# A change to a kernel

A Trainium2 kernel in raw Bass. Each change is traced through the code before it is run; then its result is given, and at the end why.

## The inputs

From the reference program:

~~~python
kernel_name = 'mk_macaron_d1_jaxref_r8_3f3598'
~~~

The reference program's inputs, by name, type and shape:

~~~text
L0_attn_x: float32 [2, 1024, 128]
L0_attn_q_w1: float32 [128, 128]
L0_attn_q_b1: float32 [128]
L0_attn_q_w2: float32 [128, 128]
L0_attn_q_b2: float32 [128]
L0_attn_k_w1: float32 [128, 128]
L0_attn_k_b1: float32 [128]
L0_attn_k_w2: float32 [128, 128]
L0_attn_k_b2: float32 [128]
L0_attn_v_w: float32 [128, 128]
L0_attn_v_b: float32 [128]
L0_attn_g_w: float32 [128, 128]
L0_attn_g_b: float32 [128]
L0_attn_p_w: float32 [128, 128]
L0_attn_p_b: float32 [128]
L0_ffn_cn_w1: float32 [128, 128]
L0_ffn_cn_b1: float32 [128]
L0_ffn_cn_w2: float32 [128, 64]
L0_ffn_cn_b2: float32 [64]
L0_ffn_cn_w3: float32 [64, 32]
L0_ffn_cn_b3: float32 [32]
L0_ffn_cn_w4: float32 [32, 1]
L0_ffn_cn_b4: float32 [1]
L0_ffn_gc_w1: float32 [128, 64]
L0_ffn_gc_b1: float32 [64]
L0_ffn_gc_w2: float32 [64, 32]
L0_ffn_gc_b2: float32 [32]
L0_ffn_gc_w3: float32 [32, 1]
L0_ffn_gc_b3: float32 [1]
L0_ffn_adaptive_range: float32 [1]
~~~

## The kernel

This version passes the check below. Parts that the changes do not touch are left out, as marked.

~~~python
import concourse.bass as bass
import concourse.mybir as mybir
from concourse.alu_op_type import AluOpType as ALU
from contextlib import ExitStack
B, N, D, H = 2, 1024, 128, 16
HD = D // H
SLOTS = B * N // D
T = N // SLOTS
GROUPS, GS = 4, SLOTS // 4
GW = GS * D
CYCLES = 3
ITEMS = CYCLES * GROUPS
SCALE = HD ** -0.5
EPS = 1e-5
EXP_TOP = 2.0 ** 60
BASE_COUPLING = 0.1
EARLY = dict(ident=(0, 128), w1=(128, 256), w1t=(256, 384), vec=(384, 400), sel=(400, 402))
NET = dict(w2=(0, 64), w3=(64, 128), w4=(128, 132), gc1=(132, 196), gc2=(196, 228), gc3=(228, 229))
ATT = dict(q1=(0, 128), k1=(128, 256), v=(256, 384), g=(384, 512), q2=(512, 640), k2=(640, 768),
           p=(768, 896), mask=(896, 1024), ones=(1024, 1152))
C1, C2, PROD, SUM, AB2, TURN2, BASE, DIR, PART, AB3 = 0, 1, 2, 3, 4, 6, 8, 10, 12, 14
VEC = dict(b1=0, b2=1, b3=2, q1=3, k1=4, v=5, b4=6, gc1=7, gc2=8, gc3=9, range=10)
ROWS = dict(g=0, q2=1, k2=2, p=3)
def width(table):
    return max(end for _, end in table.values())
def build(nc, x, early, net, att, rows, out):
    f32, bf16 = mybir.dt.float32, mybir.dt.bfloat16
    ACT = mybir.ActivationFunctionType
    scratch = nc.dram_tensor("x_mid_scratch", (B * N, D), f32).ap()
    with ExitStack() as ctx:
        def sb(name, shape, dt=f32):
            return ctx.enter_context(nc.sbuf_tensor(name, shape, dt))
        def sem(name):
            return ctx.enter_context(nc.semaphore(name))
# ... lines 35 to 38 left out
        def E(name):
            return early_sb[:, EARLY[name][0]:EARLY[name][1]]
        def W(name, parts=128):
            return net_sb[0:parts, NET[name][0]:NET[name][1]]
        def A(name):
            return att_sb[:, ATT[name][0]:ATT[name][1]]
        def vec(name, parts=128):
            at = EARLY["vec"][0] + VEC[name]
            return early_sb[0:parts, at:at + 1]
        ident = E("ident")
# ... lines 49 to 59 left out
        x_in = sb("x_in", [128, SLOTS, D])
# ... lines 61 to 63 left out
        ln = sb("ln", [128, SLOTS, D])
# ... lines 65 to 72 left out
        small = sb("small", [128, 3 * GROUPS, 4, GS])
# ... lines 74 to 76 left out
        tf = sb("tf", [128, 2 * ITEMS, GS])
        coef = sb("coef", [128, 2, 16, GROUPS, GS])
# ... lines 79 to 82 left out
        h1k = sb("h1k", [128, B, SLOTS, T])
        vT = sb("vT", [128, B, SLOTS, T])
        gate = sb("gate", [128, SLOTS, D])
        qk = sb("qk", [128, 8, GS, D])
        am = sb("am", [128, B, D])
        ai = sb("ai", [128, B, D])
        zr = sb("zr", [128, B, D])
        zi = sb("zi", [128, B, D])
        mix = sb("mix", [128, B, D])
        og = sb("og", [128, H, SLOTS, HD])
        ogT = sb("ogT", [128, H, D])
        bank = [ctx.enter_context(nc.psum_tensor(f"bank{i}", [128, 512], f32)) for i in range(8)]
        trans_ps = bank[0:2]
# ... lines 96 to 98 left out
        x_loaded = [sem(f"x_loaded{g}") for g in range(GROUPS)]
        early_loaded, net_loaded, att_loaded, rows_loaded = (
            sem(n) for n in ("early_loaded", "net_loaded", "att_loaded", "rows_loaded"))
        x_mid_stored, x_att_loaded, out_stored = (sem(n) for n in ("x_mid_stored", "x_att_loaded", "out_stored"))
        ones_ready, consts_ready, signs_ready, bias_rows_ready, pool_step, dve_step = (
            sem(n) for n in ("ones_ready", "consts_ready", "signs_ready", "bias_rows_ready", "pool_step", "dve_step"))
        alpha_ready, terms_ready, straight_ready = (sem(n) for n in ("alpha_ready", "terms_ready", "straight_ready"))
        stats_ready, moments_ready, rstd_ready, ln_ready, tln_ready = (
            sem(n) for n in ("stats_ready", "moments_ready", "rstd_ready", "ln_ready", "tln_ready"))
        trans_done, trans_read, pq_done, pq_read = (
            sem(n) for n in ("trans_done", "trans_read", "pq_done", "pq_read"))
        coupling_ready, rot_ready, finish_coef_ready, twisted_ready = (
            sem(n) for n in ("coupling_ready", "rot_ready", "finish_coef_ready", "twisted_ready"))
        pre_ready, l2_done, gelu2_done, l3_done, gelu3_done, l4_done, tanh_done = (
            sem(n) for n in ("pre_ready", "l2_done", "gelu2_done", "l3_done", "gelu3_done", "l4_done", "tanh_done"))
        gf_pe, gf_act, x_mid_ready, x_out_ready = (sem(n) for n in ("gf_pe", "gf_act", "x_mid_ready", "x_out_ready"))
        proj1_done, proj1_read, qk_done, exp_done, clamp_done, log_done, soft_done = (
            sem(n) for n in ("proj1_done", "proj1_read", "qk_done", "exp_done", "clamp_done", "log_done",
                             "soft_done"))
        a_done, am_ready, zsum_done, mix_ready, mixed_done, og_ready, proj_done, x_att_ready = (
            sem(n) for n in ("a_done", "am_ready", "zsum_done", "mix_ready", "mixed_done", "og_ready",
                             "proj_done", "x_att_ready"))
        def use_ln(f, g):
            return 24 * f + (0, 1, 3, 5)[g]
        def use_pre(f, s):
            return 24 * f + ((2, 4, 6, 7)[s] if s < GROUPS else GROUPS + s)
        def use_ln_att(g):
            return 16 + g
        def use_og(hg):
            return 20 + hg
        LN_SRC = [x_in, x_mid, x_att]
        def group(t, g):
            return t[:, GS * g:GS * g + GS]
        block = ctx.enter_context(nc.Block())
        @block.sync
        def _(sp):
            x_v = x.rearrange("(p s) f -> p s f", p=128)
            for g in range(GROUPS):
                sp.dma_start(group(x_in, g), x_v[:, GS * g:GS * g + GS, :]).then_inc(x_loaded[g], 16)
            sp.dma_start(rows_sb[:, :], rows).then_inc(rows_loaded, 16)
            sp.dma_start(att_sb[:, :], att).then_inc(att_loaded, 16)
# ... lines 140 to 155 left out
        def _(pool):
            steps = [0]
            def then(ins):
                steps[0] += 1
                ins.then_inc(pool_step, 1)
                pool.wait_ge(pool_step, steps[0])
            def rstd(n):
                mv, o = moments[:, n], small[:, n]
                pool.wait_ge(moments_ready, n + 1)
                nc.gpsimd.tensor_scalar(o[:, 0], mv[:, :, 0], -1.0, 0.0, ALU.mult, ALU.add)
                then(nc.gpsimd.tensor_scalar(o[:, 1], mv[:, :, 1], 1.0, EPS, ALU.mult, ALU.add))
                then(nc.gpsimd.tensor_tensor(o[:, 2], o[:, 1], minus_half[:, :], ALU.pow))
                nc.gpsimd.tensor_tensor(o[:, 3], o[:, 2], o[:, 0], ALU.mult).then_inc(rstd_ready, 1)
            def rotate(f, g):
                pool.wait_ge(coupling_ready, 2 * GROUPS * f + g + 1)
                for j in range(GS):
                    at = GS * g + j
                    last = nc.gpsimd.tensor_scalar(rot[:, at], pq[:, at, 0], coef[:, f, C1, g, j:j + 1],
                                                   -1.0, ALU.mult, ALU.mult)
                then(last)
                nc.gpsimd.tensor_tensor(group(rot, g), group(rot, g), group(pq, g)[:, :, 1],
                                        ALU.add).then_inc(rot_ready, 1)
            def finish_terms(f):
                def rows(first, count=1):
                    return coef[:, f, first:first + count].rearrange("p r g j -> p r (g j)")
                pool.wait_ge(coupling_ready, 2 * GROUPS * (f + 1))
                pool.wait_ge(alpha_ready, f + 1)
                nc.gpsimd.tensor_tensor(rows(PROD), rows(C1), rows(C2), ALU.mult)
                then(nc.gpsimd.tensor_tensor(rows(SUM), rows(C1), rows(C2), ALU.add))
                for row, src, by, plus in ((AB2, PROD, -0.5, 0.5), (AB2 + 1, SUM, 0.5, 0.0),
                                           (TURN2, SUM, -0.5, 0.0), (TURN2 + 1, PROD, -0.5, 0.5)):
                    last = nc.gpsimd.tensor_scalar(rows(row), rows(src), by, plus, ALU.mult, ALU.add)
                then(last)
                nc.gpsimd.tensor_scalar(rows(DIR, 2), rows(TURN2, 2), range_03, 0.0, ALU.mult, ALU.add)
                then(nc.gpsimd.tensor_scalar(rows(BASE, 2), rows(TURN2, 2), alpha[:, f:f + 1], 0.0,
                                             ALU.mult, ALU.add))
                nc.gpsimd.tensor_tensor(rows(BASE, 2), rows(BASE, 2), rows(AB2, 2),
                                        ALU.add).then_inc(terms_ready, 1)
            def scale_twisted(f, g):
                pool.wait_ge(tln_ready, GROUPS * f + g + 1)
                pool.wait_ge(finish_coef_ready, GROUPS * f + g + 1)
                for j in range(GS):
                    t = tln[:, GS * g + j]
                    last = nc.gpsimd.tensor_scalar(t, t, coef[:, f, AB3 + 1, g, j:j + 1], 0.0,
                                                   ALU.mult, ALU.add)
                last.then_inc(twisted_ready, 1)
# ... lines 202 to 204 left out
            for g in range(GROUPS):
                rstd(g)
            pool.wait_ge(rows_loaded, 16)
            pool.wait_ge(early_loaded, 16)
            then(nc.gpsimd.tensor_copy(row_hi[:, :], rows_sb[:, :]))
            then(nc.gpsimd.tensor_tensor(row_rest[:, :], rows_sb[:, :], row_hi[:, :], ALU.subtract))
# ... lines 211 to 215 left out
            then(nc.gpsimd.tensor_scalar(row_part[:, :], row_rest[:, :], ident[0:3, 2:3], 0.0, ALU.mult, ALU.add))
            nc.gpsimd.tensor_tensor(bias_rows[0:3, :], row_pick[:, :], row_part[:, :],
                                    ALU.add).then_inc(bias_rows_ready, 1)
            pool.wait_ge(bias_rows_ready, 1)
            for g in range(GROUPS):
                rotate(0, g)
            finish_terms(0)
            scale_twisted(0, 0)
            for g in range(GROUPS):
                if g + 1 < GROUPS:
                    scale_twisted(0, g + 1)
                rstd(GROUPS + g)
            for g in range(GROUPS):
                rstd(2 * GROUPS + g)
            for g in range(GROUPS):
                rotate(1, g)
            finish_terms(1)
            for g in range(GROUPS):
                scale_twisted(1, g)
        @block.scalar
        def _(act):
            act.dma_start(early_sb[:, :], early).then_inc(early_loaded, 16)
            act.dma_start(net_sb[:, :], net).then_inc(net_loaded, 16)
            nc.scalar.preload_act_table_set("gelu_and_others")
            def take_transposed(use, dst, func=ACT.Identity, bias=0.0):
                act.wait_ge(trans_done, use + 1)
                nc.scalar.activation(dst, trans_ps[use % 2][:, :], func, bias=bias).then_inc(trans_read, 1)
            def gelu1(f, s):
                n = ITEMS * f + s
                if n >= 2:
                    act.wait_ge(l2_done, n - 1)
                take_transposed(use_pre(f, s), h1[:, n % 2], ACT.Gelu, vec("b1"))
            def gelu2(f, s):
                n = ITEMS * f + s
                act.wait_ge(l2_done, n + 1)
                if n >= 2:
                    act.wait_ge(l3_done, n - 1)
                nc.scalar.activation(h2[:, n % 2], l2_ps[:, 0:GW // 2], ACT.Gelu,
                                     bias=vec("b2")).then_inc(gelu2_done, 1)
            def gelu3(f, s):
                n = ITEMS * f + s
                act.wait_ge(l3_done, n + 1)
                if n >= 2:
                    act.wait_ge(l4_done, n - 1)
                nc.scalar.activation(h3[:, n % 2], l3_ps[:, 0:GW // 4], ACT.Gelu,
                                     bias=vec("b3")).then_inc(gelu3_done, 1)
            def tanh(f, s):
                n = ITEMS * f + s
                act.wait_ge(l4_done, n + 1)
                nc.scalar.activation(tf[:, n], l4_ps[:, 0:GS], ACT.Tanh, bias=half_b4, scale=0.5
                                     ).then_inc(tanh_done, 1)
            def take_ln(f, g):
                act.wait_ge(trans_done, use_ln(f, g) + 1)
                for b in range(B):
                    src = trans_ps[use_ln(f, g) % 2][:, :].rearrange("p (s b t) -> p b s t", s=GS, b=B)[:, b]
                    dst = lnT[:, GW * g:GW * g + GW].rearrange("p (s b t) -> p b s t", s=GS, b=B)[:, b]
                    last = nc.scalar.activation(dst, src, ACT.Identity, accum_out=token_sum[:, f, g, b:b + 1])
                last.then_inc(trans_read, 1)
            def normalise(n):
                act.wait_ge(rstd_ready, n + 1)
                layer, g = divmod(n, GROUPS)
                act.wait_ge((x_mid_ready, x_att_ready)[layer - 1], g + 1)
                for j in range(GS):
                    last = nc.scalar.activation(ln[:, GS * g + j], LN_SRC[layer][:, GS * g + j], ACT.Identity,
                                                scale=small[:, n, 2, j:j + 1], bias=small[:, n, 3, j:j + 1])
                last.then_inc(ln_ready, 1)
            def twist(f, g):
                src = group(ln, g).rearrange("p s (q e) -> p s q e", q=4)
                dst = group(tln, g).rearrange("p s (q e) -> p s q e", q=4)
                nc.scalar.activation(dst[:, :, 0:4:3], src[:, :, 2:0:-1], ACT.Identity)
                nc.scalar.activation(dst[:, :, 1:3], src[:, :, 3::-3], ACT.Identity,
                                     scale=-1.0).then_inc(tln_ready, 1)
            def context_step(f, k):
                act.wait_ge(gf_pe, 3 * f + k + 1)
                if k == 0:
                    ins = nc.scalar.activation(gf[0:64, f, 2:4], gf_ps[0:64, 8:10], ACT.Gelu, bias=vec("gc1", 64),
                                               scale=1.0 / N)
                elif k == 1:
                    wide = gf_ps[0:32, 16:18].unsqueeze(2).to_broadcast([32, B, T])
                    ins = nc.scalar.activation(g2x[:, f, :].rearrange("p (b t) -> p b t", b=B), wide, ACT.Gelu,
                                               bias=vec("gc2", 32))
                else:
                    ins = nc.scalar.activation(gf[:, f, 6:7], gf_ps[:, 24:25], ACT.Tanh, bias=half_gb3, scale=0.5)
                ins.then_inc(gf_act, 1)
            def ffn(f):
                for g in range(2):
                    if f:
                        normalise(2 * GROUPS + g)
                for g in range(2):
                    take_ln(f, g)
                for k in range(GROUPS):
                    if k >= 1:
                        gelu2(f, k - 1)
                    gelu1(f, k)
                    if k >= 2:
                        tanh(f, k - 2)
                    if k >= 1:
                        gelu3(f, k - 1)
                    if k == 2:
                        context_step(f, 1)
                    if k + 2 < GROUPS:
                        if f:
                            normalise(2 * GROUPS + k + 2)
                        take_ln(f, k + 2)
                    if k in (1, 2):
                        context_step(f, 2 * k - 2)
                gelu1(f, GROUPS)
                for k in range(GROUPS, ITEMS + 2):
                    if k < ITEMS + 1:
                        gelu2(f, k - 1)
                    tanh(f, k - 2)
                    if k + 1 < ITEMS:
                        gelu1(f, k + 1)
                    if k < ITEMS + 1:
                        gelu3(f, k - 1)
                    if GROUPS <= k < 2 * GROUPS:
                        twist(f, k - GROUPS)
            act.wait_ge(early_loaded, 16)
            for dst, src, by in ((half_b4, "b4", 0.5), (half_gb3, "gc3", 0.5), (range_07, "range", 0.7),
                                 (range_03, "range", 0.3)):
                ins = nc.scalar.activation(dst, vec(src), ACT.Identity, scale=by)
            ins.then_inc(consts_ready, 1)
            for p in (0, 96):
# ... lines 339 to 343 left out
            def take_proj1(g, i):
                dst, bias = ((h1q, vec("q1")), (h1k, vec("k1")), (vT, vec("v")), (gate, 0.0))[i]
                act.wait_ge(proj1_done, 4 * g + i + 1)
                if i == 3:
                    d, src = group(dst, g).rearrange("p s e -> p (s e)"), bank[2 + i][:, :]
                else:
                    d = dst[:, :, GS * g:GS * g + GS, :].rearrange("p b s t -> p s b t")
                    src = bank[2 + i][:, :].rearrange("p (s b t) -> p s b t", s=GS, b=B)
                nc.scalar.activation(d, src, ACT.Gelu, bias=bias).then_inc(proj1_read, 1)
# ... lines 353 to 378 left out
        def _(dve):
            steps = [0]
            def then(ins):
                steps[0] += 1
                ins.then_inc(dve_step, 1)
                dve.wait_ge(dve_step, steps[0])
            def bn_stats(n):
                layer, g = divmod(n, GROUPS)
                if layer == 0:
                    dve.wait_ge(x_loaded[g], 16)
                else:
                    dve.wait_ge((x_mid_ready, x_att_ready)[layer - 1], g + 1)
                for j in range(GS):
                    last = nc.vector.bn_stats(stats[:, n, j], LN_SRC[layer][:, GS * g + j])
                last.then_inc(stats_ready, 1)
                dve.wait_ge(stats_ready, n + 1)
                for j in range(GS):
                    last = nc.vector.bn_aggr(moments[:, n, j], stats[:, n, j])
                last.then_inc(moments_ready, 1)
            def normalise(g):
                dve.wait_ge(rstd_ready, g + 1)
                for j in range(GS):
                    last = nc.vector.tensor_scalar(ln[:, GS * g + j], x_in[:, GS * g + j],
                                                   small[:, g, 2, j:j + 1], small[:, g, 3, j:j + 1],
                                                   ALU.mult, ALU.add)
                last.then_inc(ln_ready, 1)
            def take_pq(f, g):
                for half in range(2):
                    dve.wait_ge(pq_done, 2 * (GROUPS * f + g) + half + 1)
                    at = GS * g + 2 * half
                    nc.vector.tensor_copy(pq[:, at:at + 2].rearrange("p s k e -> p (s k e)"),
                                          pq_ps[half][:, :]).then_inc(pq_read, 1)
            def update(f, s):
                cycle, g = divmod(s, GROUPS)
                dve.wait_ge(tanh_done, ITEMS * f + s - GROUPS + 1)
                nc.vector.tensor_scalar(coef[:, f, C1 + cycle - 1, g], tf[:, ITEMS * f + s - GROUPS], range_03,
                                        alpha[:, f:f + 1], ALU.mult, ALU.add).then_inc(coupling_ready, 1)
                dve.wait_ge(coupling_ready, 2 * GROUPS * f + s - GROUPS + 1)
                if cycle == 2:
                    dve.wait_ge(rot_ready, GROUPS * f + g + 1)
                for j in range(GS):
                    at = GS * g + j
                    if cycle == 1:
                        turn, base = pq[:, at, 1], pq[:, at, 0]
                    else:
                        turn, base = rot[:, at], pre[:, at]
                    nc.vector.scalar_tensor_tensor(
                        pre[:, at], turn, coef[:, f, C1 + cycle - 1, g, j:j + 1], base,
                        ALU.mult, ALU.add).then_inc(pre_ready, 1)
            def finish_coef(f, g):
                dve.wait_ge(tanh_done, ITEMS * f + 2 * GROUPS + g + 1)
                dve.wait_ge(terms_ready, f + 1)
                t = tf[:, ITEMS * f + 2 * GROUPS + g].unsqueeze(1).to_broadcast([128, 2, GS])
                then(nc.vector.tensor_tensor(coef[:, f, PART:PART + 2, g], coef[:, f, DIR:DIR + 2, g], t,
                                             ALU.mult))
                nc.vector.tensor_tensor(coef[:, f, AB3:AB3 + 2, g], coef[:, f, PART:PART + 2, g],
                                        coef[:, f, BASE:BASE + 2, g], ALU.add).then_inc(finish_coef_ready, 1)
            def finish_straight(f, g):
                src, dst = ((x_in, x_mid), (x_att, x_out))[f]
                dve.wait_ge(finish_coef_ready, GROUPS * f + g + 1)
                for j in range(GS):
                    at = GS * g + j
                    last = nc.vector.scalar_tensor_tensor(
                        dst[:, at], ln[:, at], coef[:, f, AB3, g, j:j + 1], src[:, at], ALU.mult, ALU.add)
                last.then_inc(straight_ready, 1)
            def finish_twisted(f, g):
                dst = (x_mid, x_out)[f]
                dve.wait_ge(straight_ready, GROUPS * f + g + 1)
                dve.wait_ge(twisted_ready, GROUPS * f + g + 1)
                nc.vector.tensor_tensor(group(dst, g), group(dst, g), group(tln, g),
                                        ALU.add).then_inc((x_mid_ready, x_out_ready)[f], 1)
            def ffn_cycles(f):
                dve.wait_ge(consts_ready, 1)
                dve.wait_ge(gf_act, 3 * f + 3)
                nc.vector.tensor_scalar(alpha[:, f:f + 1], gf[:, f, 6:7], range_07, BASE_COUPLING,
                                        ALU.mult, ALU.add).then_inc(alpha_ready, 1)
                dve.wait_ge(alpha_ready, f + 1)
                for s in range(GROUPS, ITEMS):
                    update(f, s)
                finish_coef(f, 0)
                finish_straight(f, 0)
                for g in range(GROUPS):
                    if g + 1 < GROUPS:
                        finish_coef(f, g + 1)
                        finish_straight(f, g + 1)
                    finish_twisted(f, g)
                    if f == 0:
                        bn_stats(GROUPS + g)
            bn_stats(0)
            bn_stats(1)
            for g in range(GROUPS):
                normalise(g)
                if g + 2 < GROUPS:
                    bn_stats(g + 2)
                if g == 2:
                    take_pq(0, 0)
            for g in range(1, GROUPS):
                take_pq(0, g)
            ffn_cycles(0)
            def mix_first(b):
                dve.wait_ge(a_done, b + 1)
                nc.vector.tensor_tensor(am[:, b], bank[6 + b][:, 0:D], A("mask"), ALU.mult).then_inc(am_ready, 1)
            def mix_second(b):
                dve.wait_ge(zsum_done, b + 1)
                nc.vector.tensor_scalar(zr[:, b], bank[6 + b][:, D:2 * D], float(D), None, ALU.add)
                dve.wait_ge(am_ready, b + 1)
                then(nc.vector.tensor_tensor(ai[:, b], am[:, b], ident, ALU.add))
                then(nc.vector.reciprocal(zi[:, b], zr[:, b]))
                nc.vector.tensor_tensor(mix[:, b], ai[:, b], zi[:, b], ALU.mult).then_inc(mix_ready, 1)
            dve.wait_ge(att_loaded, 16)
            for n in range(8 + 3):
                if n >= 3:
                    dve.wait_ge(log_done, n - 2)
                    e = qk[:, n - 3].rearrange("p s e -> p (s e)")
                    nc.vector.tensor_tensor(e, e, soft_ps[(n - 3) % 6][:, :], ALU.max).then_inc(soft_done, 1)
                if n < 8:
                    dve.wait_ge(exp_done, n + 1)
                    e = qk[:, n].rearrange("p s e -> p (s e)")
                    nc.vector.tensor_scalar(e, e, EXP_TOP, None, ALU.min).then_inc(clamp_done, 1)
                if n == 8:
                    mix_first(0)
# ... lines 500 to 503 left out
            for g in range(GROUPS):
                dve.wait_ge(mixed_done, g + 1)
                nc.vector.tensor_tensor(og[:, :, GS * g:GS * g + GS, :].rearrange("p h j n -> p j h n"),
                                        bank[2 + g][:, :].rearrange("p (j h n) -> p j h n", j=GS, h=H),
                                        group(gate, g).rearrange("p j (h n) -> p j h n", h=H),
                                        ALU.mult).then_inc(og_ready, 1)
            dve.wait_ge(x_att_loaded, 16 * B)
            for hg in range(GROUPS):
                dve.wait_ge(proj_done, hg + 1)
                r = group(x_att, hg).rearrange("p h e -> p (h e)")
                nc.vector.tensor_tensor(r, bank[2 + hg][:, :], r, ALU.add).then_inc(x_att_ready, 1)
                bn_stats(2 * GROUPS + hg)
            for g in range(GROUPS):
                take_pq(1, g)
            ffn_cycles(1)
        @block.tensor
        def _(pe):
            def keep_warm(free_bank, times):
                for _ in range(times):
                    nc.tensor.matmul(free_bank[:, 0:128], ones_bf[:, :], ones_bf[:, :], start=True, stop=True)
            def transpose_group(use, tiles, first_ready=None):
                if use >= 2:
                    pe.wait_ge(trans_read, use - 1)
                for j, tile in enumerate(tiles):
                    if first_ready is not None:
                        pe.wait_ge(pre_ready, first_ready + j)
                    last = nc.tensor.transpose(trans_ps[use % 2][:, D * j:D * j + D], tile, ident)
                last.then_inc(trans_done, 1)
            def transpose_ln(layer, g, use):
                pe.wait_ge(ln_ready, GROUPS * layer + g + 1)
                transpose_group(use, [ln[:, GS * g + j] for j in range(GS)])
            def products_pq(f, g):
                pe.wait_ge(trans_read, use_ln(f, g) + 1)
                for half in range(2):
                    if f or g:
                        pe.wait_ge(pq_read, 2 * (GROUPS * f + g) + half - 1)
                    for j in range(2):
                        at = D * (GS * g + 2 * half + j)
                        last = nc.tensor.matmul(pq_ps[half][:, 2 * D * j:2 * D * (j + 1)], lnT[:, at:at + D],
                                                early_sb[:, EARLY["w1"][0]:EARLY["w1t"][1]],
                                                start=True, stop=True)
                    last.then_inc(pq_done, 1)
            def transpose_pre(f, s):
                cycle, g = divmod(s, GROUPS)
                if cycle == 0:
                    pe.wait_ge(pq_read, 2 * (GROUPS * f + g) + 2)
                    tiles = [pq[:, GS * g + j, 0] for j in range(GS)]
                    transpose_group(use_pre(f, s), tiles)
                else:
                    tiles = [pre[:, GS * g + j] for j in range(GS)]
                    transpose_group(use_pre(f, s), tiles, first_ready=GS * (2 * GROUPS * f + s - GROUPS) + 1)
            def layer2(f, s):
                n = ITEMS * f + s
                pe.wait_ge(trans_read, use_pre(f, s) + 1)
                if n:
                    pe.wait_ge(gelu2_done, n)
                if n == ITEMS:
                    pe.wait_ge(x_att_ready, 3)
                for half in range(2):
                    last = nc.tensor.matmul(l2_ps[64 * half:64 * half + 64, 0:GW // 2], W("w2"),
                                            h1[:, n % 2, GW // 2 * half:GW // 2 * (half + 1)],
                                            start=True, stop=True)
                last.then_inc(l2_done, 1)
            def layer3(f, s):
                n = ITEMS * f + s
                pe.wait_ge(gelu2_done, n + 1)
                if n:
                    pe.wait_ge(gelu3_done, n)
                if n == ITEMS:
                    pe.wait_ge(x_att_ready, 4)
                for half in range(2):
                    last = nc.tensor.matmul(l3_ps[64 * half:64 * half + 64, 0:D], W("w3"),
                                            h2[:, n % 2, D * half:D * half + D], start=True, stop=True)
                last.then_inc(l3_done, 1)
            def layer4(f, s):
                n = ITEMS * f + s
                pe.wait_ge(gelu3_done, n + 1)
                if n:
                    pe.wait_ge(tanh_done, n)
                nc.tensor.matmul(l4_ps[:, 0:GS], h3[:, n % 2], W("w4"), start=True, stop=True).then_inc(l4_done, 1)
            def context_step(f, k):
                if k == 0:
                    pe.wait_ge(trans_read, use_ln(f, GROUPS - 1) + 1)
                    for g in range(GROUPS):
                        ins = nc.tensor.matmul(gf_ps[0:64, 8:10], W("gc1"), token_sum[:, f, g],
                                               start=(g == 0), stop=(g == GROUPS - 1))
                else:
                    pe.wait_ge(gf_act, 3 * f + k)
                    if k == 1:
                        ins = nc.tensor.matmul(gf_ps[0:32, 16:18], W("gc2", 64), gf[0:64, f, 2:4],
                                               start=True, stop=True)
                    else:
                        ins = nc.tensor.matmul(gf_ps[:, 24:25], g2x[:, f], W("gc3", 32), start=True, stop=True)
                ins.then_inc(gf_pe, 1)
            def ffn(f):
                transpose_ln(2 * f, 0, use_ln(f, 0))
                transpose_ln(2 * f, 1, use_ln(f, 1))
                products_pq(f, 0)
                for k in range(GROUPS):
                    transpose_pre(f, k)
                    if k >= 2:
                        layer4(f, k - 2)
                    if k >= 1:
                        layer3(f, k - 1)
                    if k == 2:
                        context_step(f, 1)
                    if k + 2 < GROUPS:
                        transpose_ln(2 * f, k + 2, use_ln(f, k + 2))
                    if k + 1 < GROUPS:
                        products_pq(f, k + 1)
                    if k in (1, 2):
                        context_step(f, 2 * k - 2)
                    layer2(f, k)
                transpose_pre(f, GROUPS)
                for k in range(GROUPS, ITEMS + 2):
                    if k + 1 < ITEMS:
                        transpose_pre(f, k + 1)
                    layer4(f, k - 2)
                    if k < ITEMS + 1:
                        layer3(f, k - 1)
                    if k < ITEMS:
                        layer2(f, k)
            def biased(dst, row, tiles, weights):
                bias = bias_rows[:, D * ROWS[row]:D * ROWS[row] + D].unsqueeze(1).to_broadcast([128, GS, D])
                nc.tensor.matmul(dst[:, :].rearrange("p (j e) -> p j e", j=GS), ones_bf[:, :], bias,
                                 start=True, stop=False, skip_group_check=True)
                for j, tile in enumerate(tiles):
                    last = nc.tensor.matmul(dst[:, D * j:D * j + D], tile, weights, start=False,
                                            stop=(j == GS - 1), skip_group_check=True)
                return last
# ... lines 634 to 638 left out
            ffn(0)
            pe.wait_ge(gelu2_done, ITEMS)
            pe.wait_ge(gelu3_done, ITEMS)
            pe.wait_ge(att_loaded, 16)
            pe.wait_ge(bias_rows_ready, 1)
            transpose_ln(1, 0, use_ln_att(0))
            for g in range(GROUPS):
                pe.wait_ge(trans_read, use_ln_att(g) + 1)
                for i, name in enumerate(("q1", "k1", "v")):
                    if g:
                        pe.wait_ge(proj1_read, 4 * (g - 1) + i + 1)
                    nc.tensor.matmul(bank[2 + i][:, :], A(name), lnT[:, GW * g:GW * g + GW],
                                     start=True, stop=True).then_inc(proj1_done, 1)
                if g + 1 < GROUPS:
                    transpose_ln(1, g + 1, use_ln_att(g + 1))
# ... lines 654 to 657 left out
            def softplus_inputs(i):
                b, u = divmod(i, 2)
                for x_, (h, row) in enumerate(((h1q, "q2"), (h1k, "k2"))):
                    n = 2 * i + x_
                    if i == 2:
                        pe.wait_ge(trans_read, use_ln_att(GROUPS - 1) + 1)
                    elif i < 2:
                        pe.wait_ge(proj1_read, 4 * (GROUPS - 1) + n + 1)
                    else:
                        pe.wait_ge(soft_done, n - 5)
                    tiles = [h[:, b, 8 * u + 2 * j:8 * u + 2 * j + 2, :].rearrange("p s t -> p (s t)")
                             for j in range(GS)]
                    biased(soft_ps[n % 6], row, tiles, A(row)).then_inc(qk_done, 1)
            def product_qk(i):
                b, u = divmod(i, 2)
                pe.wait_ge(soft_done, 2 * i + 2)
                if i == 0:
                    pe.wait_ge(tanh_done, ITEMS)
                for j in range(GS):
                    last = nc.tensor.matmul(bank[6 + b][:, 0:D], qk[:, 2 * i + 1, j], qk[:, 2 * i, j],
                                            start=(u == 0 and j == 0), stop=(u == 1 and j == GS - 1))
                if u == 1:
                    last.then_inc(a_done, 1)
            def z_sum(b):
                pe.wait_ge(am_ready, b + 1)
                nc.tensor.matmul(bank[6 + b][:, D:2 * D], A("ones"), am[:, b], start=True,
                                 stop=True).then_inc(zsum_done, 1)
            softplus_inputs(0)
            softplus_inputs(1)
            softplus_inputs(2)
            product_qk(0)
            softplus_inputs(3)
            product_qk(1)
            z_sum(0)
            product_qk(2)
            product_qk(3)
            z_sum(1)
            for g in range(GROUPS):
                pe.wait_ge(soft_done, 8)
                pe.wait_ge(mix_ready, B)
                for j in range(GS):
                    for b in range(B):
                        last = nc.tensor.matmul(bank[2 + g][T * b:T * b + T, D * j:D * j + D],
                                                vT[:, b, GS * g + j, :], mix[:, b], start=True, stop=True)
                last.then_inc(mixed_done, 1)
            pe.wait_ge(og_ready, GROUPS)
            def transpose_og(hg):
                transpose_group(use_og(hg), [og[:, GS * hg + j].rearrange("p j n -> p (j n)") for j in range(GS)])
            transpose_og(0)
            for hg in range(GROUPS):
                if hg + 1 < GROUPS:
                    transpose_og(hg + 1)
                pe.wait_ge(trans_read, use_og(hg) + 1)
                biased(bank[2 + hg], "p", [ogT[:, GS * hg + j] for j in range(GS)], A("p")).then_inc(proj_done, 1)
            pe.wait_ge(x_att_ready, 2)
            ffn(1)
def kernel(**inputs):
# ... lines 715 to 722 left out
    def put(dst, table, name, value, row=0, col=0):
        c = table[name][0] + col
        dst[row:row + value.shape[0], c:c + value.shape[1]] = value
# ... lines 726 to 735 left out
    for name, (value, times) in columns.items():
        v = np.tile(value, times)
# ... lines 738 to 749 left out
    rows = np.tile(np.concatenate([a["attn_g_b"], a["attn_q_b2"], a["attn_k_b2"], a["attn_p_b"]])[None], (3, 1))
# ... lines 751 to 753 left out
    args = [nc.dram_tensor(f"in_{k}", v.shape, mb.dt.from_np(v.dtype), kind="ExternalInput").ap()
            for k, v in arrays.items()]
    out = nc.dram_tensor("out_x", (B * N, D), mb.dt.float32, kind="ExternalOutput").ap()
# ... lines 757 to 760 left out
~~~

## The check

Each version is built for the chip and then run in the instruction-level simulator with its race detector on. The run must end, and the outputs must be finite and agree with the reference within bounds. A version can fail by a data race, a semaphore race, a deadlock, NaN or inf, wrong values, a read of memory that it has not written, or a refusal by the build. The simulator fills memory that was never written with NaN and refuses most reads of bytes that still belong to an earlier tile.

## Change 1, to the kernel above

~~~diff
--- before.py
+++ after.py
@@ -86,7 +86,6 @@
         qk = sb("qk", [128, 8, GS, D])
         am = sb("am", [128, B, D])
         ai = sb("ai", [128, B, D])
-        zr = sb("zr", [128, B, D])
         zi = sb("zi", [128, B, D])
         mix = sb("mix", [128, B, D])
         og = sb("og", [128, H, SLOTS, HD])
@@ -102,7 +101,9 @@
         x_mid_stored, x_att_loaded, out_stored = (sem(n) for n in ("x_mid_stored", "x_att_loaded", "out_stored"))
         ones_ready, consts_ready, signs_ready, bias_rows_ready, pool_step, dve_step = (
             sem(n) for n in ("ones_ready", "consts_ready", "signs_ready", "bias_rows_ready", "pool_step", "dve_step"))
-        alpha_ready, terms_ready, straight_ready = (sem(n) for n in ("alpha_ready", "terms_ready", "straight_ready"))
+        alpha_ready, terms_ready, straight_ready, ln_first_ready = (
+            sem(n) for n in ("alpha_ready", "terms_ready", "straight_ready", "ln_first_ready"))
+        part_ready = sem("part_ready")
         stats_ready, moments_ready, rstd_ready, ln_ready, tln_ready = (
             sem(n) for n in ("stats_ready", "moments_ready", "rstd_ready", "ln_ready", "tln_ready"))
         trans_done, trans_read, pq_done, pq_read = (
@@ -119,9 +120,9 @@
             sem(n) for n in ("a_done", "am_ready", "zsum_done", "mix_ready", "mixed_done", "og_ready",
                              "proj_done", "x_att_ready"))
         def use_ln(f, g):
-            return 24 * f + (0, 1, 3, 5)[g]
+            return 24 * f + (0, 1, 2, 4)[g]
         def use_pre(f, s):
-            return 24 * f + ((2, 4, 6, 7)[s] if s < GROUPS else GROUPS + s)
+            return 24 * f + ((3, 5, 6, 7)[s] if s < GROUPS else GROUPS + s)
         def use_ln_att(g):
             return 16 + g
         def use_og(hg):
@@ -175,10 +176,10 @@
                 then(last)
                 nc.gpsimd.tensor_tensor(group(rot, g), group(rot, g), group(pq, g)[:, :, 1],
                                         ALU.add).then_inc(rot_ready, 1)
-            def finish_terms(f):
+            def finish_terms(f, h):
                 def rows(first, count=1):
-                    return coef[:, f, first:first + count].rearrange("p r g j -> p r (g j)")
-                pool.wait_ge(coupling_ready, 2 * GROUPS * (f + 1))
+                    return coef[:, f, first:first + count, 2 * h:2 * h + 2].rearrange("p r g j -> p r (g j)")
+                pool.wait_ge(coupling_ready, 2 * GROUPS * f + GROUPS + 2 * h + 2)
                 pool.wait_ge(alpha_ready, f + 1)
                 nc.gpsimd.tensor_tensor(rows(PROD), rows(C1), rows(C2), ALU.mult)
                 then(nc.gpsimd.tensor_tensor(rows(SUM), rows(C1), rows(C2), ALU.add))
@@ -219,7 +220,8 @@
             pool.wait_ge(bias_rows_ready, 1)
             for g in range(GROUPS):
                 rotate(0, g)
-            finish_terms(0)
+            finish_terms(0, 0)
+            finish_terms(0, 1)
             scale_twisted(0, 0)
             for g in range(GROUPS):
                 if g + 1 < GROUPS:
@@ -229,7 +231,8 @@
                 rstd(2 * GROUPS + g)
             for g in range(GROUPS):
                 rotate(1, g)
-            finish_terms(1)
+            finish_terms(1, 0)
+            finish_terms(1, 1)
             for g in range(GROUPS):
                 scale_twisted(1, g)
         @block.scalar
@@ -275,10 +278,10 @@
                 act.wait_ge(rstd_ready, n + 1)
                 layer, g = divmod(n, GROUPS)
                 act.wait_ge((x_mid_ready, x_att_ready)[layer - 1], g + 1)
-                for j in range(GS):
+                for j in range(GS // 2):
                     last = nc.scalar.activation(ln[:, GS * g + j], LN_SRC[layer][:, GS * g + j], ACT.Identity,
                                                 scale=small[:, n, 2, j:j + 1], bias=small[:, n, 3, j:j + 1])
-                last.then_inc(ln_ready, 1)
+                last.then_inc(ln_first_ready, 1)
             def twist(f, g):
                 src = group(ln, g).rearrange("p s (q e) -> p s q e", q=4)
                 dst = group(tln, g).rearrange("p s (q e) -> p s q e", q=4)
@@ -298,14 +301,18 @@
                     ins = nc.scalar.activation(gf[:, f, 6:7], gf_ps[:, 24:25], ACT.Tanh, bias=half_gb3, scale=0.5)
                 ins.then_inc(gf_act, 1)
             def ffn(f):
-                for g in range(2):
-                    if f:
-                        normalise(2 * GROUPS + g)
-                for g in range(2):
-                    take_ln(f, g)
+                if f:
+                    normalise(2 * GROUPS)
+                    normalise(2 * GROUPS + 1)
+                take_ln(f, 0)
+                take_ln(f, 1)
                 for k in range(GROUPS):
                     if k >= 1:
                         gelu2(f, k - 1)
+                    if k + 2 < GROUPS:
+                        if f:
+                            normalise(2 * GROUPS + k + 2)
+                        take_ln(f, k + 2)
                     gelu1(f, k)
                     if k >= 2:
                         tanh(f, k - 2)
@@ -313,12 +320,9 @@
                         gelu3(f, k - 1)
                     if k == 2:
                         context_step(f, 1)
-                    if k + 2 < GROUPS:
-                        if f:
-                            normalise(2 * GROUPS + k + 2)
-                        take_ln(f, k + 2)
                     if k in (1, 2):
                         context_step(f, 2 * k - 2)
+                    twist(f, k)
                 gelu1(f, GROUPS)
                 for k in range(GROUPS, ITEMS + 2):
                     if k < ITEMS + 1:
@@ -328,8 +332,6 @@
                         gelu1(f, k + 1)
                     if k < ITEMS + 1:
                         gelu3(f, k - 1)
-                    if GROUPS <= k < 2 * GROUPS:
-                        twist(f, k - GROUPS)
             act.wait_ge(early_loaded, 16)
             for dst, src, by in ((half_b4, "b4", 0.5), (half_gb3, "gc3", 0.5), (range_07, "range", 0.7),
                                  (range_03, "range", 0.3)):
@@ -391,15 +393,17 @@
                 for j in range(GS):
                     last = nc.vector.bn_stats(stats[:, n, j], LN_SRC[layer][:, GS * g + j])
                 last.then_inc(stats_ready, 1)
+            def bn_moments(n):
                 dve.wait_ge(stats_ready, n + 1)
                 for j in range(GS):
                     last = nc.vector.bn_aggr(moments[:, n, j], stats[:, n, j])
                 last.then_inc(moments_ready, 1)
-            def normalise(g):
-                dve.wait_ge(rstd_ready, g + 1)
-                for j in range(GS):
-                    last = nc.vector.tensor_scalar(ln[:, GS * g + j], x_in[:, GS * g + j],
-                                                   small[:, g, 2, j:j + 1], small[:, g, 3, j:j + 1],
+            def normalise(n):
+                dve.wait_ge(rstd_ready, n + 1)
+                layer, g = divmod(n, GROUPS)
+                for j in range(GS // 2 if layer else 0, GS):
+                    last = nc.vector.tensor_scalar(ln[:, GS * g + j], LN_SRC[layer][:, GS * g + j],
+                                                   small[:, n, 2, j:j + 1], small[:, n, 3, j:j + 1],
                                                    ALU.mult, ALU.add)
                 last.then_inc(ln_ready, 1)
             def take_pq(f, g):
@@ -425,12 +429,14 @@
                     nc.vector.scalar_tensor_tensor(
                         pre[:, at], turn, coef[:, f, C1 + cycle - 1, g, j:j + 1], base,
                         ALU.mult, ALU.add).then_inc(pre_ready, 1)
+            def finish_part(f, g):
+                dve.wait_ge(tanh_done, ITEMS * f + 2 * GROUPS + g + 1)
+                dve.wait_ge(terms_ready, 2 * f + g // 2 + 1)
+                t = tf[:, ITEMS * f + 2 * GROUPS + g].unsqueeze(1).to_broadcast([128, 2, GS])
+                nc.vector.tensor_tensor(coef[:, f, PART:PART + 2, g], coef[:, f, DIR:DIR + 2, g], t,
+                                        ALU.mult).then_inc(part_ready, 1)
             def finish_coef(f, g):
-                dve.wait_ge(tanh_done, ITEMS * f + 2 * GROUPS + g + 1)
-                dve.wait_ge(terms_ready, f + 1)
-                t = tf[:, ITEMS * f + 2 * GROUPS + g].unsqueeze(1).to_broadcast([128, 2, GS])
-                then(nc.vector.tensor_tensor(coef[:, f, PART:PART + 2, g], coef[:, f, DIR:DIR + 2, g], t,
-                                             ALU.mult))
+                dve.wait_ge(part_ready, GROUPS * f + g + 1)
                 nc.vector.tensor_tensor(coef[:, f, AB3:AB3 + 2, g], coef[:, f, PART:PART + 2, g],
                                         coef[:, f, BASE:BASE + 2, g], ALU.add).then_inc(finish_coef_ready, 1)
             def finish_straight(f, g):
@@ -455,21 +461,38 @@
                 dve.wait_ge(alpha_ready, f + 1)
                 for s in range(GROUPS, ITEMS):
                     update(f, s)
+                finish_part(f, 0)
                 finish_coef(f, 0)
                 finish_straight(f, 0)
+                finish_part(f, 1)
+                finish_coef(f, 1)
                 for g in range(GROUPS):
                     if g + 1 < GROUPS:
-                        finish_coef(f, g + 1)
                         finish_straight(f, g + 1)
                     finish_twisted(f, g)
+                    if g + 2 < GROUPS and f:
+                        finish_part(f, g + 2)
+                        finish_coef(f, g + 2)
                     if f == 0:
+                        if g + 2 < GROUPS:
+                            finish_part(f, g + 2)
                         bn_stats(GROUPS + g)
+                        if g + 2 < GROUPS:
+                            finish_coef(f, g + 2)
+                        bn_moments(GROUPS + g)
+                        if g >= 1:
+                            normalise(GROUPS + g - 1)
+                if f == 0:
+                    normalise(2 * GROUPS - 1)
             bn_stats(0)
+            bn_moments(0)
             bn_stats(1)
+            bn_moments(1)
             for g in range(GROUPS):
                 normalise(g)
                 if g + 2 < GROUPS:
                     bn_stats(g + 2)
+                    bn_moments(g + 2)
                 if g == 2:
                     take_pq(0, 0)
             for g in range(1, GROUPS):
@@ -478,12 +501,11 @@
             def mix_first(b):
                 dve.wait_ge(a_done, b + 1)
                 nc.vector.tensor_tensor(am[:, b], bank[6 + b][:, 0:D], A("mask"), ALU.mult).then_inc(am_ready, 1)
+                dve.wait_ge(am_ready, b + 1)
+                nc.vector.tensor_tensor(ai[:, b], am[:, b], ident, ALU.add)
             def mix_second(b):
                 dve.wait_ge(zsum_done, b + 1)
-                nc.vector.tensor_scalar(zr[:, b], bank[6 + b][:, D:2 * D], float(D), None, ALU.add)
-                dve.wait_ge(am_ready, b + 1)
-                then(nc.vector.tensor_tensor(ai[:, b], am[:, b], ident, ALU.add))
-                then(nc.vector.reciprocal(zi[:, b], zr[:, b]))
+                then(nc.vector.reciprocal(zi[:, b], bank[6 + b][:, D:2 * D]))
                 nc.vector.tensor_tensor(mix[:, b], ai[:, b], zi[:, b], ALU.mult).then_inc(mix_ready, 1)
             dve.wait_ge(att_loaded, 16)
             for n in range(8 + 3):
@@ -513,7 +535,12 @@
                 r = group(x_att, hg).rearrange("p h e -> p (h e)")
                 nc.vector.tensor_tensor(r, bank[2 + hg][:, :], r, ALU.add).then_inc(x_att_ready, 1)
                 bn_stats(2 * GROUPS + hg)
-            for g in range(GROUPS):
+                bn_moments(2 * GROUPS + hg)
+                if hg >= 1:
+                    normalise(2 * GROUPS + hg - 1)
+            take_pq(1, 0)
+            normalise(3 * GROUPS - 1)
+            for g in range(1, GROUPS):
                 take_pq(1, g)
             ffn_cycles(1)
         @block.tensor
@@ -531,6 +558,8 @@
                 last.then_inc(trans_done, 1)
             def transpose_ln(layer, g, use):
                 pe.wait_ge(ln_ready, GROUPS * layer + g + 1)
+                if layer:
+                    pe.wait_ge(ln_first_ready, GROUPS * (layer - 1) + g + 1)
                 transpose_group(use, [ln[:, GS * g + j] for j in range(GS)])
             def products_pq(f, g):
                 pe.wait_ge(trans_read, use_ln(f, g) + 1)
@@ -600,6 +629,8 @@
                 transpose_ln(2 * f, 1, use_ln(f, 1))
                 products_pq(f, 0)
                 for k in range(GROUPS):
+                    if k + 2 < GROUPS:
+                        transpose_ln(2 * f, k + 2, use_ln(f, k + 2))
                     transpose_pre(f, k)
                     if k >= 2:
                         layer4(f, k - 2)
@@ -607,8 +638,6 @@
                         layer3(f, k - 1)
                     if k == 2:
                         context_step(f, 1)
-                    if k + 2 < GROUPS:
-                        transpose_ln(2 * f, k + 2, use_ln(f, k + 2))
                     if k + 1 < GROUPS:
                         products_pq(f, k + 1)
                     if k in (1, 2):
@@ -616,9 +645,9 @@
                     layer2(f, k)
                 transpose_pre(f, GROUPS)
                 for k in range(GROUPS, ITEMS + 2):
+                    layer4(f, k - 2)
                     if k + 1 < ITEMS:
                         transpose_pre(f, k + 1)
-                    layer4(f, k - 2)
                     if k < ITEMS + 1:
                         layer3(f, k - 1)
                     if k < ITEMS:
@@ -668,20 +697,31 @@
                     tiles = [h[:, b, 8 * u + 2 * j:8 * u + 2 * j + 2, :].rearrange("p s t -> p (s t)")
                              for j in range(GS)]
                     biased(soft_ps[n % 6], row, tiles, A(row)).then_inc(qk_done, 1)
+            def d_sum(b):
+                return nc.tensor.matmul(bank[6 + b][:, D:2 * D], A("ones"), A("ones"), start=True, stop=False,
+                                 skip_group_check=True)
             def product_qk(i):
                 b, u = divmod(i, 2)
                 pe.wait_ge(soft_done, 2 * i + 2)
                 if i == 0:
                     pe.wait_ge(tanh_done, ITEMS)
                 for j in range(GS):
-                    last = nc.tensor.matmul(bank[6 + b][:, 0:D], qk[:, 2 * i + 1, j], qk[:, 2 * i, j],
+                    nc.tensor.matmul(bank[6 + b][:, 0:D], qk[:, 2 * i + 1, j], qk[:, 2 * i, j],
                                             start=(u == 0 and j == 0), stop=(u == 1 and j == GS - 1))
                 if u == 1:
-                    last.then_inc(a_done, 1)
+                    d_sum(b).then_inc(a_done, 1)
             def z_sum(b):
                 pe.wait_ge(am_ready, b + 1)
-                nc.tensor.matmul(bank[6 + b][:, D:2 * D], A("ones"), am[:, b], start=True,
-                                 stop=True).then_inc(zsum_done, 1)
+                nc.tensor.matmul(bank[6 + b][:, D:2 * D], A("ones"), am[:, b], start=False, stop=True,
+                                 skip_group_check=True).then_inc(zsum_done, 1)
+            def mix_values(b, groups):
+                pe.wait_ge(mix_ready, b + 1)
+                for g in groups:
+                    for j in range(GS):
+                        last = nc.tensor.matmul(bank[2 + g][T * b:T * b + T, D * j:D * j + D],
+                                                vT[:, b, GS * g + j, :], mix[:, b], start=True, stop=True)
+                    if b == B - 1:
+                        last.then_inc(mixed_done, 1)
             softplus_inputs(0)
             softplus_inputs(1)
             softplus_inputs(2)
@@ -691,15 +731,11 @@
             z_sum(0)
             product_qk(2)
             product_qk(3)
+            pe.wait_ge(soft_done, 8)
+            mix_values(0, [0])
             z_sum(1)
-            for g in range(GROUPS):
-                pe.wait_ge(soft_done, 8)
-                pe.wait_ge(mix_ready, B)
-                for j in range(GS):
-                    for b in range(B):
-                        last = nc.tensor.matmul(bank[2 + g][T * b:T * b + T, D * j:D * j + D],
-                                                vT[:, b, GS * g + j, :], mix[:, b], start=True, stop=True)
-                last.then_inc(mixed_done, 1)
+            mix_values(0, range(1, GROUPS))
+            mix_values(1, range(GROUPS))
             pe.wait_ge(og_ready, GROUPS)
             def transpose_og(hg):
                 transpose_group(use_og(hg), [og[:, GS * hg + j].rearrange("p j n -> p (j n)") for j in range(GS)])
~~~

### Trace

1. The diff, in order.
- `zr` removed (SBUF). New semaphores `ln_first_ready`, `part_ready`.
- `use_ln` becomes (0,1,2,4), `use_pre` becomes (3,5,6,7): slots of `trans_ps`, `trans_done`, `trans_read`.
- `finish_terms(f, h)`: half of the `coef` groups each, `coupling_ready`, `terms_ready`.
- ACT `normalise`: j = 0,1 only, increments `ln_first_ready`. ACT `ffn`: `take_ln` ahead of `gelu1`, `twist(f, k)` moved into the first loop (`ln`, `tln`).
- DVE: `bn_stats` split off `bn_moments`; `normalise(n)` does j = 2,3 for layers 1 and 2; `finish_part` split off; `ffn_cycles` reordered.
- `mix_first` now makes `ai`; `mix_second` takes a reciprocal straight from PSUM.
- PE: `transpose_ln` waits twice and is moved; `layer4` moved; `d_sum` added (banks 6, 7, columns 128:256); `mix_values` replaces the mixing loop (banks 2 to 5).

2. Transposition slots. PE order: ln0 (0), ln1 (1); k=0: ln2 (2), pre0 (3); k=1: ln3 (4), pre1 (5); k=2: pre2 (6); k=3: pre3 (7); then pre4 (8). ACT order: `take_ln` 0, 1; k=0: `take_ln` 2, `gelu1` 0; k=1: `gelu2(0)`, `take_ln` 3, `gelu1` 1; k=2: 6; k=3: 7; then 8. Both run 0,1,2,...,8, so the counts of `trans_done` and `trans_read` name the right tile, and `pe.wait_ge(trans_read, use - 1)` still guards the parity bank.

3. Can the new order lock the first loop for f=0? PE k=0 waits for `ln_ready` 3 before `transpose_pre(0)`. DVE runs `normalise(2)` before `take_pq(0, 0)`, and `products_pq(0, 0)` precedes the wait on PE, so both advance. `pre0` needs `pq_read` 2, which comes next. At k=1 PE wants `ln_ready` 4, from `normalise(3)` directly after `take_pq(0, 0)`. ACT at k=1 does `gelu2(0)`, fed by `layer2(0)` at the end of PE k=0, then `take_ln(3)`, fed by the first PE act of k=1. `context_step(f, 0)` wants `trans_read` 5, that is slots 0 to 4, met by `take_ln(3)`. At k=2 PE's `layer4(0)` follows `gelu3(0)` of ACT k=1. No cycle.

4. The later loop: `layer4(f, k - 2)` now precedes `transpose_pre(f, k + 1)`. At k=4, `layer4(2)` needs `gelu3_done` 3, ACT k=3, and `tanh_done` 2, tanh(1) in ACT k=3; neither needs transposition 5. At k=8, `layer4(6)` needs gelu3(6) of ACT k=7, which stands after gelu1(8), whose transposition PE issued at k=7. At k=12 and 13 no transposition remains. It runs through.

5. `finish_terms`. `coupling_ready` rises 8 times per f, s = 4..11. h=0 waits for 8f+6: cycle 1 whole, cycle 2 groups 0 and 1. h=1 waits for 8f+8. `terms_ready` becomes 2f+1, 2f+2; `2 * f + g // 2 + 1` gives 1,1,2,2 for f=0 and 3,3,4,4 for f=1. Does DVE `finish_part(f, 0)` collide with Pool writing half 1? It reads and writes `coef` group 0 only; Pool writes groups 2 and 3 with `2 * h:2 * h + 2`. Disjoint bytes.

6. `part_ready`. Calls in order 0,1,2,3 for each f; counts 4f+g+1, each waited by its own `finish_coef`, which replaces the removed `then`. Values 1..4, then 5..8, DVE the sole incrementer. The sum reads PART only after it has landed.

7. DVE against Pool for f=0. At g=1 DVE runs `normalise(4)`, waiting for `rstd_ready` 5. Pool's `rstd(4)` stands after `scale_twisted(0, 1)`, which needs `finish_coef` 1, issued before the loop, and `moments_ready` 5, issued at g=0. At g=2 `normalise(5)` needs `rstd(5)`, behind `scale_twisted(0, 2)`, whose coefficient came at g=0. At g=3, `normalise(6)` similarly. The closing `normalise(7)` needs `rstd(7)`, with `moments` 8 issued at g=3. It moves.

8. `ln` overwritten too early? In layer 1 DVE writes slots 4g+2, 4g+3 of a group only after `finish_twisted(0, g)`, which waited for `twisted_ready`. Pool gave that after `tln_ready`, so ACT's `twist(0, g)` had read `ln`; DVE's own `finish_straight` is covered by the wait for `straight_ready` in `finish_twisted`, and PE's transposition lies before `pq_done`. ACT's half waits for `x_mid_ready`, later than all of these. Counts: `ln_first_ready` 4 after layer 1, 8 after layer 2; the wait `GROUPS * (layer - 1) + g + 1` gives 1..4 and 5..8. `ln_ready` gives 4, 8, 12 from DVE alone. ACT's layer 1 calls are in left-out lines; the verdict takes only that they still call `normalise` per group.

9. `twist(f, k)` early: is `ln` group k written? `take_ln(f, k)` precedes it on ACT (k=0: 0,1,2; k=1: 3), waiting for `trans_done`; PE had waited for `ln_ready` (for f=0 DVE writes all four slots) and, for f=1, for `ln_first_ready` too. So both halves are visible. `tln` for f=1: ACT has already waited for `x_mid_ready` 4, after DVE read the old `tln`. Ordered.

10. Layer 2. In the hg loop DVE does `normalise(8)`, (9), (10), then `take_pq(1, 0)`, then `normalise(11)`. `take_pq(1, 0)` needs PE through slots 24 and 25 and `products_pq(1, 0)`: `ln_ready` 10, `ln_first_ready` 6, `take_ln(1, 0)`. ACT gives `normalise(8)`, (9), then `take_ln`. `normalise(11)` is not required for that. PE at k=0 needs `ln_ready` 11, already given. At k=1 it needs 12, given after `take_pq(1, 0)`. Closed.

11. `d_sum`: ones times ones over K=128 gives 128 in every element, equal to the removed `float(D)`, if `att`'s `ones` holds ones; its filling is left out, but the removed lines already formed column sums with it. Its `start=True` clears the bits of the whole bank across four quadrants (the Trainium skill's PSUM page). Does that harm the A product in columns 0:128? That group ended with u=1, j=3 just before, and only bits are cleared, not data. `z_sum(b)` then adds with `start=False` on columns whose bits `d_sum` set.

12. Does anything clear bank 7 between `d_sum(1)` and `z_sum(1)`? Only `mix_values(0, [0])` intervenes, on bank 2. For b=0, `z_sum(0)` follows `product_qk(1)` at once. DVE's read of bank 6+b starts at `a_done`, now carried by `d_sum` itself, so no PE write overlaps it; `z_sum` waits for `am_ready`. The reciprocal has one PSUM input, read as fp32, after `zsum_done`.

13. `ai` has no semaphore of its own now. `mix` reads it after `then(reciprocal)`; VectorE is strict FIFO, as the PSUM page states, and the wait on the later reciprocal covers the earlier `ai` write. `am` is awaited before `ai`. Good.

14. `mix_values`. Before writing banks 2 to 5 PE waits for `soft_done` 8, so every soft read is over. `mix_values(0, [0])` waits for `mix_ready` 1, needing `z_sum(0)`, issued earlier. Could the left-out DVE order want `z_sum(1)` first? `mix_first(1)` needs `a_done` 2, already issued by `product_qk(3)`; `mix_second(0)` precedes (1), as the per-b count of `mix_ready` already requires. `mixed_done` rises only on b=1, four times, after the b=0 writes in PE order. Halves 64b lie in different quadrants, each product is a single start/stop matmul, so the loop swap changes no value.

15. Weighing: no fault met. The riskiest new access is the `start=False` accumulation of `z_sum(1)` onto `d_sum(1)`; it is closed by the intervening `mix_values(0, [0])` writing `bank[2 + g]` only. Next is DVE overwriting half of `ln`, closed by `dve.wait_ge(twisted_ready, GROUPS * f + g + 1)`. The forecast is a pass, with the remaining risk in left-out lines.

Verdict before the run: it passes the check (chance of passing: 88 in 100).

### Result

The version passed the check.

## Why change 1 passed

A near version failed with a data race:

~~~text
PsumBankConflict: PSUM bank conflict (core 0): DVE READ(bank6) and the earlier PE WRITE(bank6) both use PSUM bank 6, partitions 0-31, and nothing orders them: the earlier instruction is PE instruction #293 and engine DVE is only synchronized with PE instructions through #292.
Prior Instruction I-1762 :  PE Matmult out=[dt.float32@bank6_set+128:[[512, 128], [1, 128]]] in=[dt.float32@att_sb_set+1024:[[1152, 128], [1, 128]], dt.float32@att_sb_set+1024:[[1152, 128], [1, 128]]] start_tensor_calc=True stop_tensor_calc=False tile_size=(128, 128) tile_position=(0, 0) 
[cut]
~~~

From that version to this one (the hunks that bear on the fault; 2 others are left out):

~~~diff
--- before.py
+++ after.py
@@ -698,4 +698,7 @@
                              for j in range(GS)]
                     biased(soft_ps[n % 6], row, tiles, A(row)).then_inc(qk_done, 1)
+            def d_sum(b):
+                return nc.tensor.matmul(bank[6 + b][:, D:2 * D], A("ones"), A("ones"), start=True, stop=False,
+                                 skip_group_check=True)
             def product_qk(i):
                 b, u = divmod(i, 2)
@@ -704,16 +707,15 @@
                     pe.wait_ge(tanh_done, ITEMS)
                 for j in range(GS):
-                    last = nc.tensor.matmul(bank[6 + b][:, 0:D], qk[:, 2 * i + 1, j], qk[:, 2 * i, j],
+                    nc.tensor.matmul(bank[6 + b][:, 0:D], qk[:, 2 * i + 1, j], qk[:, 2 * i, j],
                                             start=(u == 0 and j == 0), stop=(u == 1 and j == GS - 1))
                 if u == 1:
-                    last.then_inc(a_done, 1)
+                    d_sum(b).then_inc(a_done, 1)
             def z_sum(b):
-                z = bank[6 + b][:, D:2 * D]
-                nc.tensor.matmul(z, A("ones"), A("ones"), start=True, stop=False)
                 pe.wait_ge(am_ready, b + 1)
-                nc.tensor.matmul(z, A("ones"), am[:, b], start=False, stop=True).then_inc(zsum_done, 1)
-            def mix_values(b):
+                nc.tensor.matmul(bank[6 + b][:, D:2 * D], A("ones"), am[:, b], start=False, stop=True,
+                                 skip_group_check=True).then_inc(zsum_done, 1)
+            def mix_values(b, groups):
                 pe.wait_ge(mix_ready, b + 1)
-                for g in range(GROUPS):
+                for g in groups:
                     for j in range(GS):
                         last = nc.tensor.matmul(bank[2 + g][T * b:T * b + T, D * j:D * j + D],
~~~

The place most easily broken is bank 6 (and bank 7 for b=1) while DVE reads the A product. `mix_first` waits for `a_done` and reads `bank[6 + b][:, 0:D]`. The added matmul of ones by ones writes columns `D:2 * D` of the same bank. `d_sum(b).then_inc(a_done, 1)` keeps it right: the increment sits on the last PE write before the read. The next PE write to that bank is `z_sum`, behind `pe.wait_ge(am_ready, b + 1)`, so DVE has finished.

The near version put `a_done` on the last product and issued the ones matmul at the top of `z_sum`, ahead of the `am_ready` wait. Its message fits: the PE write is `bank6_set+128`, both inputs are `att_sb_set+1024` (`A("ones")`), with start True and stop False. It is PE #293, while DVE is synchronized only through #292, likely the product that carried `a_done`. The DVE read is likely that of `mix_first(0)`; the printed part does not give its operand.

The rule comes from the message and the Trainium skill's PSUM page: two engines conflict by bank and 32-partition quadrant, even at disjoint columns. The value holds because `start=True` clears only written-bits, not the A data, and `z_sum` adds with `start=False`. How the near version would behave on a chip: not run.

The trace in hindsight. The forecast was right. Step 12 decided it: `a_done` is "now carried by `d_sum` itself", and `z_sum` waits for `am_ready`; the near version's message shows the race those two lines exclude. Step 15 ranked the accumulation of `z_sum(1)` as the riskiest access, whereas the near run failed on the DVE read of bank 6, which step 12 had closed. Step 8 (ACT's layer 1 calls), step 11 (the contents of `ones`) and step 14 (DVE's order of `mix_first` and `mix_second`) leaned on left-out lines. The pass settles for this run that those lines agree, since values matched and nothing locked.

To carry over. When a matmul is added to a PSUM bank and quadrant that another engine reads, check that the semaphore releasing the reader sits on the last matmul written there before the read, or on a later matmul, even if the columns are disjoint, and that the next write waits for the reader.
